# A change to a kernel

A Trainium2 kernel in raw Bass. Each change is traced through the code before it is run; then its result is given, and at the end why.

## The inputs

From the reference program:

~~~python
kernel_name = 'mk_gnn_ffn_d4_gnn_r8_4c58d2'
~~~

The reference program's inputs, by name, type and shape:

~~~text
x: float32 [6250, 256]
src: int32 [100000]
dst: int32 [100000]
edge_attr_64: float32 [100000, 64]
node_vec1: float32 [6250, 1]
L0_gnn_ln_gamma: float32 [256]
L0_gnn_ln_beta: float32 [256]
L0_gnn_Wq: float32 [256, 256]
L0_gnn_bq: float32 [256]
L0_gnn_Wk: float32 [256, 256]
L0_gnn_bk: float32 [256]
L0_gnn_Wv: float32 [256, 256]
L0_gnn_bv: float32 [256]
L0_gnn_Wskip: float32 [256, 256]
L0_gnn_bskip: float32 [256]
L0_ffn_gamma: float32 [256]
L0_ffn_beta: float32 [256]
L0_ffn_Wr: float32 [256, 8]
L0_ffn_br: float32 [8]
L0_ffn_W1: float32 [8, 256, 512]
L0_ffn_b1: float32 [8, 512]
L0_ffn_W2: float32 [8, 512, 256]
L0_ffn_b2: float32 [8, 256]
L1_gnn_w0: float32 [256, 256]
L1_gnn_w1: float32 [256, 256]
L1_ffn_W_gat: float32 [256, 16]
L1_ffn_att_src: float32 [4, 4]
L1_ffn_att_dst: float32 [4, 4]
L1_ffn_b_gat: float32 [16]
L1_ffn_ln_gamma: float32 [16]
L1_ffn_ln_beta: float32 [16]
L1_ffn_W1: float32 [4, 256, 512]
L1_ffn_b1: float32 [4, 512]
L1_ffn_W2: float32 [4, 512, 256]
L1_ffn_b2: float32 [4, 256]
L1_ffn_edge_index: int32 [2, 131072]
L2_gnn_W_self: float32 [256, 256]
L2_gnn_W_func: float32 [256, 256]
L2_gnn_W_att: float32 [1, 576]
L2_ffn_router_w: float32 [8, 256]
L2_ffn_w1: float32 [8, 256, 256]
L2_ffn_b1: float32 [8, 256]
L2_ffn_w2: float32 [8, 256, 256]
L2_ffn_b2: float32 [8, 256]
L3_gnn_weight: float32 [256, 256]
L3_gnn_attn_l: float32 [4, 64]
L3_gnn_attn_r: float32 [4, 64]
L3_ffn_gate_w: float32 [256, 8]
L3_ffn_gate_b: float32 [8]
L3_ffn_w1: float32 [8, 256, 1024]
L3_ffn_b1: float32 [8, 1024]
L3_ffn_w2: float32 [8, 1024, 256]
L3_ffn_b2: float32 [8, 256]
~~~

## The kernel

This version passes the check below. Parts that the changes do not touch are left out, as marked.

~~~python
from contextlib import ExitStack
import concourse.bass as bass
from concourse import mybir
F32 = mybir.dt.float32
BF16 = mybir.dt.bfloat16
I32 = mybir.dt.int32
U32 = mybir.dt.uint32
ALU = mybir.AluOpType
ACT = mybir.ActivationFunctionType
AX = mybir.AxisListType
ds = bass.ds
P = 128
N = 6250
D = 256
DC = D // P
T = -(-N // P)
LAST = N - (T - 1) * P
Q = 4
# ... lines 19 to 25 left out
    def sb(self, name, shape, dt=F32):
        return self.ctx.enter_context(self.nc.sbuf_tensor(f"{self.name}_{name}", shape, dt))
    def ps(self, name, shape, dt=F32):
        return self.ctx.enter_context(self.nc.psum_tensor(f"{self.name}_{name}", shape, dt))
# ... lines 30 to 49 left out
def steps(eng, n, stages, lead=4, tail=0, unroll=2, in_order=False):
    total = n + max(lag for lag, _ in stages)
    if not in_order:
        stages = sorted(stages, key=lambda s: -s[0])
    def emit(s, slot, peeled):
        turns = [fn(s - lag, (slot - lag) % unroll) for lag, fn in stages if not peeled or 0 <= s - lag < n]
        turns = [t for t in turns if t is not None]
        while turns:
            turns = [t for t in turns if next(t, turns) is not turns]
    rounds = max(0, (n - lead - tail) // unroll)
    for s in range(min(lead, total)):
        emit(s, s % unroll, True)
    if rounds:
        with eng.Fori(0, rounds) as i:
            for k in range(unroll):
                emit(i * unroll + (lead + k), (lead + k) % unroll, False)
    for s in range(lead + unroll * rounds, total):
        emit(s, s % unroll, True)
def fixed(q):
    return isinstance(q, int)
def wait_free(eng, sem, count, q, need=1):
    if not fixed(q) or count >= need:
        eng.wait_ge(sem, count)
# ... lines 73 to 107 left out
        sb = lambda n, s, dt: ctx.enter_context(nc.sbuf_tensor(f"{name}_{n}", s, dt))
        self.src = sb("src", [P, self.tiles], I32)
# ... lines 110 to 112 left out
def sort_edges(nc, core, L, src_d, dst_d, attr_d=None, watt_d=None):
    C, CC, TE = L.cols, L.chunk, L.tiles
    assert C % CC == 0 and L.edges % 2 == 0
    full, rest = L.edges // C, L.edges % C
    with Phase(nc, f"sort_{L.name}") as ph:
        src = ph.sb("src", [P, C], I32)
# ... lines 119 to 121 left out
        far = ph.sb("far", [P, C])
# ... lines 123 to 125 left out
        rows = ph.sb("rows", [P, C], I32)
# ... lines 127 to 147 left out
        listed, filled, d, placed, tot, colsum, colend, blksum, slots, nothing, staged, stored, attr_in, ewd = [
            ph.sem(n) for n in ("listed", "filled", "dve", "placed", "tot", "colsum", "colend", "blksum", "slots",
                                "nothing", "staged", "stored", "attr_in", "attr_done")]
# ... lines 151 to 163 left out
        with nc.Block() as block:
            @block.sync
            def _(sp):
# ... lines 167 to 185 left out
                sp.dma_start(fill[:].rearrange("p t k -> p (t k)"),
                             L.dram.rearrange("(p t) k -> p (t k)", p=P)).then_inc(slots, 16)
            @block.vector
            def _(dve):
                n = [0]
                def done(ins):
                    n[0] += 1
                    ins.then_inc(d, 1)
# ... lines 194 to 285 left out
                dve.tensor_copy(rows[:], rl[:]).then_inc(tot, 1)
                dve.wait_ge(slots, 17)
                dve.tensor_copy(L.src[:], fill[:, :, 0])
                dve.tensor_copy(L.dst[:], fillf[:, :, 1])
                if L.extra is not None:
                    dve.tensor_copy(L.extra[:], fillf[:, :, 2])
            @block.tensor
            def _(pe):
# ... lines 294 to 300 left out
                for k in range(nblk):
                    ins = pe.matmul(blk[:, k, 0:bw], core.ones[0:T, 0:1], cmp[:, k * bw:(k + 1) * bw],
                                    start=True, stop=True)
                ins.then_inc(blksum, 1)
            @block.scalar
            def _(act):
                act.wait_ge(tot, 4)
                def stage(q, par):
                    wait_free(act, freed[par], (q - par) * (8 * Q), q)
                    w = min(Q, C - Q * q) if fixed(q) else Q
                    act.copy(stage_rec[:, par, 0:4 * w], rec[:, ds(q * Q, w), :].rearrange("p c k -> p (c k)"))
                    act.copy(stage_row[:, par, 0:w], rows[:, ds(q * Q, w)]).then_inc(staged, 1)
                steps(act, cols_q, [(0, stage)], tail=1)
            @block.gpsimd
            def _(pool):
                pool.iota(slot_i[:], pattern=[[1, TE]], base=0, channel_multiplier=0).then_inc(slots, 1)
                pool.wait_ge(placed, 16)
                bound = pool.to_reg(P * TE - 1)
                def store(q, par):
# ... lines 320 to 322 left out
                    for j in range(w):
                        pool.indirect_dma_start(
                            L.dram, bass.IndirectOffsetOnAxis(ap=stage_row[:, par, j:j + 1], axis=0),
                            stage_rec[:, par, 4 * j:4 * j + 4], None,
                            bounds_check=bound, oob_is_err=False).then_inc(freed[par], 16)
                steps(pool, cols_q, [(0, store)], tail=1)
class Own:
# ... lines 330 to 334 left out
    def mark(self, ins):
        self.k += 1
        ins.then_inc(self.sem, 1)
# ... lines 338 to 340 left out
    def then(self, ins):
        self.mark(ins)
        self.eng.wait_ge(self.sem, self.first + self.k)
def copy_f(dve, out, in_):
    return dve.tensor_scalar(out, in_, 1.0, None, ALU.mult)
def rows_of(table, t, a=0, b=None):
    return table[ds(t * P, P), a:(table.shape[1] if b is None else b)]
def statistics(nc, core, inp, name):
    with Phase(nc, name) as ph:
        st = ph.sb("st", [P, T, 6])
# ... lines 351 to 355 left out
        with nc.Block() as block:
            @block.vector
            def _(dve):
                with dve.Fori(0, T) as t:
                    dve.bn_stats(st[:, ds(t, 1), :].rearrange("p o d -> p (o d)"),
# ... lines 361 to 363 left out
                o.then(dve.tensor_tensor(half[:], st[:, :, 1], st[:, :, 4], ALU.subtract))
                o.then(dve.tensor_scalar(half[:], half[:], 0.5, None, ALU.mult))
                o.then(dve.tensor_tensor(half[:], half[:], half[:], ALU.mult))
                o.then(dve.tensor_tensor(mean[:], st[:, :, 1], st[:, :, 4], ALU.add))
                o.then(dve.tensor_scalar(mean[:], mean[:], 0.5, None, ALU.mult))
                o.then(dve.tensor_tensor(ve[:], st[:, :, 2], st[:, :, 5], ALU.add))
# ... lines 370 to 384 left out
def normalize(nc, core, out, name, add=True):
    with Phase(nc, name) as ph:
        z_ready = ph.sem("z_ready")
        with nc.Block() as block:
            @block.scalar
            def _(act):
                def scale(t, par):
                    act.activation(out[:, ds(t, 1), :].rearrange("p o d -> p (o d)"),
                                   core.x[:, ds(t, 1), :].rearrange("p o d -> p (o d)"), ACT.Identity,
                                   bias=core.nmean[:, ds(t, 1)], scale=core.rstd[:, ds(t, 1)]).then_inc(z_ready, 1)
                steps(act, T, [(0, scale)])
            if add:
                @block.vector
                def _(dve):
# ... lines 399 to 402 left out
                    steps(dve, T, [(0, add_z)])
def load_transposed(nc, core, parts, name):
    with Phase(nc, name) as ph:
        raw = ph.sb("raw", [P, 2 * len(parts), D])
        tp = ph.ps("tp", [P, 2, 512])
        got, turned, copied = [ph.sem(n) for n in ("got", "turned", "copied")]
# ... lines 409 to 412 left out
        with nc.Block() as block:
            @block.sync
            def _(sp):
                for k, dst, w, r0, n in pieces:
                    sp.dma_start(raw[0:n, k, :], w[r0:r0 + n, :]).then_inc(got, 16)
            @block.tensor
            def _(pe):
                pe.wait_ge(got, 16 * len(pieces))
# ... lines 421 to 429 left out
            def _(act):
                i = 0
                for k, dst, w, r0, n in pieces:
                    for c in range(DC):
                        act.wait_ge(turned, i + 1)
                        act.copy(dst[:, c, r0:r0 + n], tp[:, i % 2, 0:n]).then_inc(copied, 1)
                        i += 1
def project(nc, core, name, inp, nout, w_loads, w_sb=None, bias_loads=(), affine=None, add_to_x=False,
            stores=(), keep_z=None, to_sbuf=(), att=(), att_loads=()):
    with Phase(nc, name) as ph:
        W = w_sb if w_sb is not None else ph.sb("w", [P, DC, nout])
# ... lines 441 to 445 left out
        ztp = ph.ps("ztp", [P, 2, 512])
        op = ph.ps("op", [P, 2, banks, 512])
        bias = ph.sb("bias", [P, nout]) if bias_loads else None
        gb = ph.sb("gb", [P, 2, D]) if affine else None
        attw = ph.sb("attw", [P, len(att), D]) if att else None
        prod = ph.sb("prod", [P, 2, D]) if att else None
        (loaded, z_raw, aff, z_ready, turned, zt_ready, out_done, evac, own_att, sbuf_done, xadd) = [
            ph.sem(n) for n in ("loaded", "z_raw", "affine", "z_ready", "turned", "zt_ready", "out_done", "evac",
                                "own_att", "sbuf_done", "xadd")]
        st = [ph.sem("stored0"), ph.sem("stored1")]
# ... lines 456 to 458 left out
        with nc.Block() as block:
            @block.sync
            def _(sp):
                def ld(dst, src):
                    sp.dma_start(dst, src).then_inc(loaded, 16)
# ... lines 464 to 466 left out
                for c0, v in bias_loads:
                    ld(bias[:, c0:c0 + v.shape[0]], v.rearrange("(o n) -> o n", o=1).to_broadcast([P, v.shape[0]]))
# ... lines 469 to 473 left out
                def store(t, par):
# ... lines 475 to 477 left out
                    for table, what, a, b, c0 in stores:
                        if isinstance(what, str):
                            src = zs[:, par, a:b] if what == "z" else osb[:, par, a:b]
                        else:
                            src = what[:, ds(t, 1), a:b].rearrange("p o d -> p (o d)")
                        sp.dma_start(rows_of(table, t, c0, c0 + b - a), src).then_inc(st[par], 16)
                if stores:
                    steps(sp, T, [(0, store)])
                    sp.wait_ge(st[0], per_store * ((T + 1) // 2))
                    sp.wait_ge(st[1], per_store * (T // 2))
            @block.scalar
            def _(act):
                def scale(t, par):
# ... lines 491 to 493 left out
                    if any(isinstance(s[1], str) and s[1] == "z" for s in stores):
                        wait_free(act, st[par], (t - par) * (per_store // 2), t)
                    act.activation(zs[:, par, :], inp[:, ds(t, 1), :].rearrange("p o d -> p (o d)"), ACT.Identity,
                                   bias=core.nmean[:, ds(t, 1)], scale=core.rstd[:, ds(t, 1)]).then_inc(z_raw, 1)
                def copy_t(t, par):
                    act.wait_ge(turned, t + 1)
                    wait_free(act, out_done, t - 1, t)
                    act.copy(zt[:, par].rearrange("p c k -> p (c k)"), ztp[:, par, 0:DC * P]).then_inc(zt_ready, 1)
                def to_sb(t, par):
                    act.wait_ge(evac, t + 1)
                    for k, (dst, c0) in enumerate(to_sbuf):
                        ins = act.copy(dst[:, ds(t, 1), :].rearrange("p o d -> p (o d)"),
                                       osb[:, par, c0:c0 + dst.shape[2]])
                    ins.then_inc(sbuf_done, 1)
                stages = [(0, scale), (1, copy_t)]
                if to_sbuf:
                    stages.append((2, to_sb))
                steps(act, T, stages)
            @block.tensor
            def _(pe):
                pe.wait_ge(loaded, 16 * n_loads[0])
                def turn(t, par):
                    pe.wait_ge(zsem, (t + 1) * zper)
                    wait_free(pe, zt_ready, t - 1, t)
                    for c in range(DC):
                        ins = pe.transpose(ztp[:, par, c * P:(c + 1) * P], zs[:, par, c * P:(c + 1) * P],
                                           core.ident[:])
                    ins.then_inc(turned, 1)
                def multiply(t, par):
                    pe.wait_ge(zt_ready, t + 1)
                    wait_free(pe, evac, t - 1, t)
                    for b in range(banks):
                        for c in range(DC):
                            ins = pe.matmul(op[:, par, b, 0:bw], zt[:, par, c, :], W[:, c, b * bw:(b + 1) * bw],
                                            start=(c == 0), stop=(c == DC - 1))
                    ins.then_inc(out_done, 1)
                steps(pe, T, [(0, turn), (1, multiply)])
            @block.vector
            def _(dve):
# ... lines 533 to 536 left out
                def finish_z(t, par):
# ... lines 538 to 542 left out
                    ins = None
                    zq = zs[:, par, :].unsqueeze(1)
                    if add_to_x:
                        ins = dve.tensor_tensor(core.x[:, ds(t, 1), :], core.x[:, ds(t, 1), :], zq, ALU.add)
                    if keep_z is not None:
                        ins = copy_f(dve, keep_z[:, ds(t, 1), :], zq)
                    if ins is not None:
                        ins.then_inc(xadd, 1)
                def evacuate(t, par):
                    dve.wait_ge(out_done, t + 1)
                    if stores:
                        wait_free(dve, st[par], (t - par) * (per_store // 2), t)
                    if to_sbuf:
                        wait_free(dve, sbuf_done, t - 1, t)
                    src = op[:, par, :, 0:bw]
                    dst = osb[:, par, :].rearrange("p (b w) -> p b w", b=banks)
                    if bias is not None:
                        dve.tensor_tensor(dst, src, bias[:].rearrange("p (b w) -> p b w", b=banks),
                                          ALU.add).then_inc(evac, 1)
                    else:
                        dve.tensor_copy(dst, src).then_inc(evac, 1)
                    if att:
                        oa.at(t)
                        dve.wait_ge(evac, t + 1)
                        for k, (dst, c0, heads, width) in enumerate(att):
                            wait_free(dve, own_att, oa.first + (2 * k - 2), t, 1)
                            a = prod[:, k % 2, 0:heads * width]
                            oa.then(dve.tensor_tensor(a, osb[:, par, c0:c0 + heads * width],
                                                      attw[:, k, 0:heads * width], ALU.mult))
                            oa.mark(dve.tensor_reduce(dst[:, ds(t, 1), :].rearrange("p o d -> p (o d)"),
# ... lines 573 to 578 stand in the diff
                                bounds_check=bound, oob_is_err=False).then_inc(sem, 16)
def blocks_of(nc, engine, L, q):
    _, vals = nc.values_load_multi_w_load_instructions(L.block[0:1, ds(q * Q, Q)], engines=(engine,),
                                                       min_val=0, max_val=T - 1,
                                                       skip_runtime_bounds_check_because="made below T on chip")
    return vals
def edge_max(nc, core, L, name, heads, table, width, val, best, queries=None, extra=None, kept=None):
    H, W, dot = heads, width, queries is not None
    with Phase(nc, name) as ph:
        ix = ph.sb("ix", [P, G4, Q], I32)
        rows = ph.sb("rows", [P, G4, Q, W])
        parts = ph.sb("parts", [P, 2, P], BF16)
        rem = ph.sb("rem", [P, 2, Q * H])
        far = ph.sb("far", [P, G4, Q, P], BF16)
# ... lines 593 to 595 left out
        ptp = ph.ps("ptp", [P, P], BF16)
        mx = ph.ps("mx", [P, 4, 512])
        (made, ix_ready, taken, val_own, val_ready, parts_own, far_ready, pt_turned, pt_ready, mx_done, top_own,
         upd_own, s_ready, st_turned, st_ready, q_done, prod_own) = [ph.sem(n) for n in (
             "made", "ix_ready", "taken", "val_own", "val_ready", "parts_own", "far_ready", "pt_turned", "pt_ready",
# ... lines 601 to 607 stand in the diff
            prod = ph.sb("prod", [P, Q, W])
            stp = ph.ps("stp", [P, 2, Q, P], BF16)
            qe = ph.ps("qe", [P, Q, W])
        n = L.quads
        with nc.Block() as block:
            @block.gpsimd
            def _(pool):
                pool.memset(minus_far[:], -FAR).then_inc(made, 1)
                pool.memset(sel[:], 0.0).then_inc(made, 1)
                for k in range(3):
                    pool.wait_ge(made, k + 2)
                    pool.affine_select(out=sel[:], in_=sel[:], compare_op=ALU.not_equal, fill=1.0,
                                       base=-k * Q * H, pattern=[[-1, Q * H], [0, P]],
                                       channel_multiplier=1).then_inc(made, 1)
                bound = pool.to_reg(N - 1)
                def gather(q, slot):
# ... lines 624 to 636 stand in the diff
                    act.copy(st[:, slot % 2], stp[:, slot % 2]).then_inc(st_ready, 1)
                def copy_pt(q, slot):
                    act.wait_ge(pt_turned, q + 1)
                    wait_free(act, mx_done, (q - 1) * Q, q)
                    act.copy(pt[:, slot % 2, :], ptp[:]).then_inc(pt_ready, 1)
# ... lines 642 to 651 stand in the diff
                def turn_s(q, slot):
                    pe.wait_ge(s_ready, q + 1)
                    wait_free(pe, st_ready, q - 1, q)
                    for j in range(Q):
                        ins = pe.transpose(stp[:, slot % 2, j, :], s4[:, slot, j, :], core.ident_b[:])
                    ins.then_inc(st_turned, 1)
                def query(q, slot):
                    b = blocks_of(nc, mybir.EngineType.PE, L, q)
                    pe.wait_ge(st_ready, q + 1)
                    wait_free(pe, prod_own, q, q)
                    for j in range(Q):
                        ins = pe.matmul(qe[:, j, :], st[:, slot % 2, j, :],
                                        queries[:, ds(b[j], 1), :].rearrange("p o d -> p (o d)"),
                                        start=True, stop=True)
                    ins.then_inc(q_done, 1)
                def turn_parts(q, slot):
                    pe.wait_ge(parts_own, (q + 1) * 5)
                    wait_free(pe, pt_ready, q, q)
                    pe.transpose(ptp[:], parts[:, slot % 2, :],
                                 core.ident_b[:]).then_inc(pt_turned, 1)
                def spread(q, slot):
                    pe.wait_ge(pt_ready, q + 1)
                    pe.wait_ge(far_ready, q + 1)
                    for j in range(Q):
                        if H == 1:
                            out = mx[:, slot % 2, j * P:(j + 1) * P]
                            if j == 0:
                                wait_free(pe, top_own, q - 1, q)
# ... lines 680 to 721 stand in the diff
                    op.at(q)
                    v = val[:, ds(q * Q, Q), :]
                    sh = lambda ap: ap.rearrange("p (q h) -> p q h", h=H)
                    hi, mid, lo = (sh(parts[:, slot % 2, k * Q * H:(k + 1) * Q * H]) for k in range(3))
                    r = sh(rem[:, slot % 2, :])
                    wait_free(dve, pt_turned, q - 1, q)
                    op.mark(copy_f(dve, hi, v))
# ... lines 729 to 740 left out
                def update(q, slot):
                    b = blocks_of(nc, mybir.EngineType.DVE, L, q)
# ... lines 743 to 749 left out
                    for j in range(Q + (H > 1)):
# ... lines 751 to 755 left out
                        k = j - (H > 1)
                        if k >= 0:
                            dve.wait_ge(top_own, q + 1 if H == 1 else q * Q + (k + 1))
                            wait_free(dve, upd_own, q * Q + k, q)
# ... lines 760 to 767 stand in the diff
    HA = H * (2 if slope is not None else 1)
    R = W + H
# ... lines 770 to 776 stand in the diff
        got = [ph.gathered_sem(k) for k in range(G4)]
        if H:
            st = ph.sb("st", [P, 2, Q, P])
            wr = ph.sb("weighted", [P, 2, Q, R])
            e = ph.sb("e", [P, 2, Q, HA])
            stp = ph.ps("stp", [P, 2, Q, P])
            mep = ph.ps("mep", [P, 2, 512])
            st_turned, st_ready, me_done, e_own, ex_ready = [ph.sem(n) for n in (
                "st_turned", "st_ready", "me_done", "e_own", "ex_ready")]
            e_per = 5 if slope is not None else 1
        n = L.quads
        with nc.Block() as block:
            if kept is None:
                @block.gpsimd
                def _(pool):
                    bound = pool.to_reg(N - 1)
                    def gather(q, slot):
                        if H:
                            wait_free(pool, rows_used, q - (G4 - 1), q)
                        else:
# ... lines 797 to 809 stand in the diff
                    act.copy(st[:, slot % 2], stp[:, slot % 2]).then_inc(st_ready, 1)
                def expo(q, slot):
                    act.wait_ge(e_own, (q + 1) * e_per)
                    wait_free(act, out_done, (q - 1) * Q, q)
                    act.activation(wr[:, slot % 2, :, W:R], e[:, slot % 2, :, 0:H], ACT.Exp,
                                   scale=scale).then_inc(ex_ready, 1)
                stages = [(0, index)] * (kept is None)
# ... lines 817 to 823 stand in the diff
                    pe.wait_ge(s_ready, q + 1)
                    wait_free(pe, st_ready, q - 1, q)
                    for j in range(Q):
                        ins = pe.transpose(stp[:, slot % 2, j, :], s4[:, slot, j, :], core.ident[:])
                    ins.then_inc(st_turned, 1)
                def maxima(q, slot):
                    b = blocks_of(nc, mybir.EngineType.PE, L, q)
                    pe.wait_ge(st_ready, q + 1)
                    wait_free(pe, e_own, (q - 1) * e_per, q)
                    for j in range(Q):
                        ins = pe.matmul(mep[:, slot % 2, j * HA:(j + 1) * HA], st[:, slot % 2, j, :],
                                        ma[:, ds(b[j], 1), :].rearrange("p o d -> p (o d)"), start=True, stop=True)
                    ins.then_inc(me_done, 1)
                def collect(q, slot):
                    if H:
# ... lines 839 to 860 stand in the diff
                    yield
                    dve.wait_ge(me_done, q + 1)
                    wait_free(dve, ex_ready, q - 1, q)
                    oe.at(q)
# ... lines 865 to 879 left out
                                                         op0=ALU.mult, op1=ALU.max))
                        yield
                        oe.wait()
                        oe.mark(dve.tensor_tensor(mx, sc, mx, ALU.subtract))
# ... lines 884 to 891 stand in the diff
                    c = W // H
                    by_head = lambda ap: ap.rearrange("p q (h c) -> p q h c", h=H)
                    dve.tensor_tensor(by_head(r[:, :, 0:W]), by_head(src), bc(r[:, :, W:R], 3, [P, Q, H, c]),
                                      ALU.mult).then_inc(rows_used, 1)
                def add(q, slot):
                    b = blocks_of(nc, mybir.EngineType.DVE, L, q)
                    for j in range(Q):
                        dve.wait_ge(out_done, q * Q + (j + 1))
                        wait_free(dve, acc_own, q * Q + j, q)
                        a = acc[:, ds(b[j], 1), :]
# ... lines 902 to 910 stand in the diff
        tb = ph.sb("tb", [P, 2, table.shape[1]]) if table is not None else None
        v = ph.sb("v", [P, 2, D])
        den = ph.sb("den", [P, T, 2 * heads]) if heads else None
        has = ph.sb("has", [P, T, 2]) if select else None
        got = [ph.sem("got0"), ph.sem("got1")]
        own, pre = ph.sem("own"), ph.sem("pre")
        per = 1 + 2 * (heads > 0) + 2 * select
        with nc.Block() as block:
            if table is not None:
                @block.sync
                def _(sp):
                    def load(t, par):
                        wait_free(sp, own, (t - 1) * per, t)
                        sp.dma_start(tb[:, par, :], rows_of(table, t)).then_inc(got[par], 16)
                    steps(sp, T, [(0, load)])
            @block.vector
            def _(dve):
# ... lines 928 to 936 left out
                def tile(t, par):
# ... lines 938 to 940 left out
                    if heads:
# ... lines 942 to 946 left out
                        dve.wait_ge(got[par], (t - par) * 8 + 16)
# ... lines 948 to 956 left out
                steps(dve, T, [(0, tile)])
class Core:
    def __init__(self, nc, ctx):
        sb = lambda n, s, dt=F32: ctx.enter_context(nc.sbuf_tensor(n, s, dt))
# ... lines 961 to 966 left out
        self.ident_b = sb("ident_b", [P, P], BF16)
        self.ident4_b = sb("ident4_b", [P, 4, P], BF16)
# ... lines 969 to 971 left out
def load_x(nc, core, x):
    with Phase(nc, "load_x") as ph:
        zeroed, got = ph.sem("zeroed"), ph.sem("got")
        with nc.Block() as block:
# ... lines 976 to 979 left out
            def _(sp):
                sp.dma_start(core.x[:, 0:T - 1, :], x[0:(T - 1) * P, :].rearrange("(t p) d -> p t d", p=P)).then_inc(got, 16)
                sp.wait_ge(zeroed, 1)
                sp.dma_start(core.x[0:LAST, T - 1, :], x[(T - 1) * P:N, :]).then_inc(got, 16)
                sp.wait_ge(got, 32)
# ... lines 985 to 1000 left out
def layer0_gnn(nc, core, main, w):
# ... lines 1002 to 1004 left out
    with ExitStack() as ctx:
        sb = lambda n, s, dt=F32: ctx.enter_context(nc.sbuf_tensor(n, s, dt))
        best = sb("l0_best", [P, T, 4])
        score = sb("l0_score", [P, main.tiles, 4])
        acc = sb("l0_acc", [P, T, D + 4])
        queries = acc[:, :, 0:D]
        with nc.sbuf_tensor("l0_z", [P, T, D], F32) as z:
# ... lines 1012 to 1022 left out
        edge_max(nc, core, main, "l0_max", 4, keys, D, score, best, queries=queries)
        fill(nc, "l0_fill_acc", [(acc[:], 0.0)])
        edge_sum(nc, core, main, "l0_sum", acc, D, table=values, heads=4, val=score, ma=best, scale=0.125)
        finish_gnn(nc, core, "l0_finish", acc, 4, table=skip)
# ... lines 1027 to 1032 left out
        sb = lambda n, s, dt=F32: ctx.enter_context(nc.sbuf_tensor(f"{name}_{n}", s, dt))
# ... lines 1034 to 1037 left out
def route(nc, core, R, logits, mode, capacity=None):
    E, K, runs = R.E, R.K, R.runs
    with Phase(nc, f"{R.name}_route") as ph:
# ... lines 1041 to 1043 left out
        both = ph.sb("both", [P, T, E])
# ... lines 1045 to 1062 left out
        pre = ph.ps("pre", [P, T * E])
        totp = ph.ps("totp", [P, T * E])
# ... lines 1065 to 1168 left out
def dispatch(nc, core, R, z, sorted_rows):
    K, total = R.K, R.runs * S2
    with Phase(nc, f"{R.name}_put") as ph:
        zero = ph.sb("zero", [P, 2 * D])
        rows = ph.sb("rows", [P, G4, D])
        ix = ph.sb("ix", [P, G4, K], I32)
        zeroed, cleared, staged, taken = [ph.sem(n) for n in ("zeroed", "cleared", "staged", "taken")]
        put = [ph.gathered_sem(k) for k in range(G4)]
        with nc.Block() as block:
# ... lines 1178 to 1188 left out
            def _(act):
                def stage(t, slot):
                    wait_free(act, put[slot], (t - slot) * (16 * K // G4), t)
                    act.copy(ix[:, slot, :], R.put[:, ds(t, 1), :].rearrange("p o k -> p (o k)"))
                    act.copy(rows[:, slot, :], z[:, ds(t, 1), :].rearrange("p o d -> p (o d)")).then_inc(staged, 1)
                steps(act, T, [(0, stage)], unroll=G4)
            @block.gpsimd
            def _(pool):
                pool.wait_ge(cleared, 16)
                bound = pool.to_reg(total - 1)
# ... lines 1199 to 1207 left out
def experts(nc, core, R, sorted_rows, results, w1, b1, w2, b2, act_fn):
    E, _, HID = w1.shape
    HC = HID // P
    runs = R.runs
    with Phase(nc, f"{R.name}_ffn") as ph:
# ... lines 1213 to 1229 left out
        with nc.Block() as block:
# ... lines 1231 to 1259 left out
            def _(pe):
# ... lines 1261 to 1263 left out
                def turn(q, par):
                    pe.wait_ge(x_in[par], (q - par) * 8 + 16)
                    wait_free(pe, xt_ready, q - 1, q)
                    for h in range(2):
                        for c in range(DC):
                            ins = pe.transpose(xtp[:, par, c, h * P:(h + 1) * P], xs[:, par, h, c * P:(c + 1) * P],
                                               core.ident[:])
                    ins.then_inc(turned, 1)
                def up(q, par):
                    pe.wait_ge(xt_ready, q + 1)
                    pe.wait_ge(w1_in[par], (q - par) * 8 + 16)
                    for k in range(HC):
# ... lines 1276 to 1279 left out
                        for c in range(DC):
                            ins = pe.matmul(hp[:, k % 4, 0:S2], w1b[:, par, c, k * P:(k + 1) * P], xt[:, par, c, :],
                                            start=(c == 0), stop=(c == DC - 1))
                        ins.then_inc(h_done, 1)
                def down(q, par):
# ... lines 1285 to 1287 left out
                    for h in range(2):
                        for k in range(HC):
                            ins = pe.matmul(yp[:, par, h, :], ht[:, par, k, h * P:(h + 1) * P], w2b[:, par, k, :],
                                            start=(k == 0), stop=(k == HC - 1))
                    ins.then_inc(y_done, 1)
                steps(pe, runs, [(0, turn), (1, up), (2, down)])
            @block.scalar
            def _(act):
                act.wait_ge(b_turned, 1)
                act.copy(b1t[:], hp[:, 0, 0:E * HC]).then_inc(b_ready, 1)
                act.wait_ge(b_ready, 1)
                def activate(q, par):
# ... lines 1300 to 1302 left out
                    for k in range(HC):
                        act.wait_ge(h_done, q * HC + (k + 1))
                        act.activation(ht[:, par, k, :], hp[:, k % 4, 0:S2], act_fn,
                                       bias=b1t[:, ds(e * HC + k, 1)]).then_inc(ht_ready, 1)
# ... lines 1307 to 1319 left out
def combine(nc, core, R, results, products=None):
# ... lines 1321 to 1323 left out
    with Phase(nc, f"{R.name}_take") as ph:
        rows = ph.sb("rows", [P, G4, K, D])
        ix = ph.sb("ix", [P, G4, K], I32)
# ... lines 1327 to 1330 left out
        got = [ph.gathered_sem(k) for k in range(G4)]
        with nc.Block() as block:
            @block.scalar
            def _(act):
                def stage(t, slot):
                    wait_free(act, got[slot], (t - slot) * (16 * K // G4), t)
                    act.copy(ix[:, slot, :], R.take[:, ds(t, 1), :].rearrange("p o k -> p (o k)")).then_inc(staged, 1)
                steps(act, T, [(0, stage)], unroll=G4)
            @block.gpsimd
            def _(pool):
                bound = pool.to_reg(total - 1)
                def gather(t, slot):
# ... lines 1343 to 1345 left out
                    for k in range(K):
                        pool.indirect_dma_start(rows[:, slot, k, :], None, results,
                                                bass.IndirectOffsetOnAxis(ap=ix[:, slot, k:k + 1], axis=0),
                                                bounds_check=bound, oob_is_err=False).then_inc(got[slot], 16)
                steps(pool, T, [(0, gather)], unroll=G4)
            @block.vector
            def _(dve):
                o = Own(dve, own, K)
                def add(t, slot):
                    dve.wait_ge(got[slot], (t - slot) * (16 * K // G4) + 16 * K)
# ... lines 1356 to 1384 left out
def mixture(nc, core, name, logits, mode, k, z, w1, b1, w2, b2, act_fn, capacity=None):
    with ExitStack() as ctx:
        R = Routing(nc, ctx, name, w1.shape[0], k)
# ... lines 1388 to 1392 left out
        combine(nc, core, R, results, products=z if capacity is not None else None)
def layer0_ffn(nc, core, w):
    with ExitStack() as ctx:
        sb = lambda n, s, dt=F32: ctx.enter_context(nc.sbuf_tensor(n, s, dt))
# ... lines 1397 to 1404 left out
def layer1_gnn(nc, core, back, w):
    feats = nc.dram_tensor("l1_feats", [T * P, D], F32).ap()
    with nc.sbuf_tensor("l1_acc", [P, T, D], F32) as acc:
# ... lines 1408 to 1412 left out
def layer2_ffn(nc, core, w):
    with ExitStack() as ctx:
        sb = lambda n, s, dt=F32: ctx.enter_context(nc.sbuf_tensor(n, s, dt))
        z = sb("m2_z", [P, T, D])
        logits = sb("m2_logits", [P, T, 8])
        wr = sb("m2_router", [P, DC, 8])
# ... lines 1419 to 1426 left out
        sb = lambda n, s, dt=F32: ctx.enter_context(nc.sbuf_tensor(n, s, dt))
# ... lines 1428 to 1433 left out
def gat_self(nc, core, acc, ma, own_rows):
    H, C = 4, 4
# ... lines 1436 to 1457 left out
def gat_scores(nc, core, acc, scores, w):
    H, C = 4, 4
# ... lines 1460 to 1511 left out
def layer1_ffn(nc, core, gat, w):
    HE = 16
    table = nc.dram_tensor("gat_table", [T * P, 4 + HE], F32).ap()
    with ExitStack() as ctx:
        sb = lambda n, s, dt=F32: ctx.enter_context(nc.sbuf_tensor(n, s, dt))
# ... lines 1517 to 1522 left out
        with nc.sbuf_tensor("gat_kept", [P, gat.tiles, 4 + HE], F32) as kept:
# ... lines 1524 to 1534 left out
        with nc.sbuf_tensor("gat_z", [P, T, D], F32) as z:
# ... lines 1536 to 1549 left out
        sb = lambda n, s, dt=F32: ctx.enter_context(nc.sbuf_tensor(n, s, dt))
# ... lines 1551 to 1553 left out
        score = sb("l2_score", [P, main.tiles, 1])
# ... lines 1555 to 1567 left out
def layer3_gnn(nc, core, src_d, dst_d, w):
    H, C = 4, D // 4
    table = nc.dram_tensor("l3_table", [T * P, D + 4], F32).ap()
    left = nc.dram_tensor("l3_left", [T * P, 4], F32).ap()
    with ExitStack() as ctx:
        sb = lambda n, s, dt=F32: ctx.enter_context(nc.sbuf_tensor(n, s, dt))
# ... lines 1574 to 1581 left out
        with Phase(nc, "l3_mix") as ph:
            idx = ph.sb("idx", [P, T, 2], I32)
            ix = ph.sb("ix", [P, G4, 2], I32)
            rows = ph.sb("rows", [P, G4, D + 4])
# ... lines 1586 to 1589 left out
            prod = ph.sb("prod", [P, D])
            mixed = ph.sb("mixed", [P, 2, C])
            zeroed, listed, staged, taken, kept, own, ready, done, mix = [ph.sem(n) for n in (
                "zeroed", "listed", "staged", "taken", "kept", "own", "ready", "done", "mix")]
            got = [ph.gathered_sem(k) for k in range(G4)]
            with nc.Block() as block:
# ... lines 1596 to 1605 left out
                def _(act):
                    act.wait_ge(listed, 64)
                    def stage(t, slot):
                        wait_free(act, got[slot], (t - slot) * 8, t)
# ... lines 1610 to 1616 left out
                def _(pool):
                    bound = pool.to_reg(N - 1)
                    def gather(t, slot):
                        wait_free(pool, kept, t - 3, t)
                        pool.wait_ge(staged, t + 1)
                        pool.sem_inc(taken, 1)
                        pool.indirect_dma_start(rows[:, slot, :], None, table,
                                                bass.IndirectOffsetOnAxis(ap=ix[:, slot, 0:1], axis=0),
                                                bounds_check=bound, oob_is_err=False).then_inc(got[slot], 16)
                        pool.indirect_dma_start(lrow[:, slot, :], None, left,
                                                bass.IndirectOffsetOnAxis(ap=ix[:, slot, 1:2], axis=0),
                                                bounds_check=bound, oob_is_err=False).then_inc(got[slot], 16)
                    steps(pool, T, [(0, gather)], unroll=G4)
                @block.vector
                def _(dve):
                    dve.memset(idx[:], 0).then_inc(zeroed, 1)
                    def keep(t, slot):
                        dve.wait_ge(got[slot], (t - slot) * 8 + 32)
                        copy_f(dve, xt[:, ds(t, 1), :], rows[:, slot, 0:D].unsqueeze(1))
                        dve.tensor_tensor(alpha[:, ds(t, 1), :], lrow[:, slot, :].unsqueeze(1),
                                          rows[:, slot, D:D + H].unsqueeze(1), ALU.add).then_inc(kept, 1)
# ... lines 1638 to 1668 left out
        core = Core(nc, ctx)
# ... lines 1670 to 1706 left out
~~~

## The check

Each version is built for the chip and then run in the instruction-level simulator with its race detector on. The run must end, and the outputs must be finite and agree with the reference within bounds. A version can fail by a data race, a semaphore race, a deadlock, NaN or inf, wrong values, a read of memory that it has not written, or a refusal by the build. The simulator fills memory that was never written with NaN and refuses most reads of bytes that still belong to an earlier tile. The race detector takes semaphore waits and drains, with what follows from them, as order. Queue order serves between TensorE's matmuls and transposes, except in the row-tile case below; on another engine it does not order a compute instruction's write after an earlier compute instruction's read, whatever the distance. It also counts as data races, when nothing orders them, two engines on one PSUM bank and 32-partition quadrant, reads included; two matmuls from different row tiles of one tiling mode into one bank and quadrant; and two Pool instructions in which different Q7 cores both read or both write the same 16 partitions, the cores being counted from each operand's start partition. A wait on an engine's compute instruction covers its earlier compute instructions. Most reads of SBUF or PSUM bytes last written under another tensor's name are refused, padding included.

## Change 1, to the kernel above

~~~diff
--- before.py
+++ after.py
@@ -573,6 +573,7 @@
                                                       a.rearrange("p (h w) -> p h w", h=heads), AX.X, ALU.add))
                 steps(dve, T, [(0, finish_z), (1, evacuate)])
 G4 = 4
+S8 = 8
 def gather_quad(pool, table, ix, rows, sem, bound):
     for j in range(Q):
         pool.indirect_dma_start(rows[:, j, :], None, table, bass.IndirectOffsetOnAxis(ap=ix[:, j:j + 1], axis=0),
@@ -601,7 +602,7 @@
              "mx_done", "top_own", "upd_own", "s_ready", "st_turned", "st_ready", "q_done", "prod_own")]
         zeroed = ph.sem("zeroed")
         got = [ph.gathered_sem(k) for k in range(G4)]
-        s4 = ph.sb("s4", [P, G4, Q, P], BF16)
+        s4 = ph.sb("s4", [P, S8, Q, P], BF16)
         minus_far = ph.sb("minus_far", [P, 1])
         if dot:
             st = ph.sb("st", [P, 2, Q, P])
@@ -624,13 +625,13 @@
                     wait_free(pool, val_ready, q - (G4 - 1), q)
                     pool.wait_ge(ix_ready, q + 1)
                     pool.sem_inc(taken, 1)
-                    gather_quad(pool, table, ix[:, slot], rows[:, slot], got[slot], bound)
-                steps(pool, n, [(0, gather)], unroll=G4, lead=12)
+                    gather_quad(pool, table, ix[:, slot % G4], rows[:, slot % G4], got[slot % G4], bound)
+                steps(pool, n, [(0, gather)], unroll=S8, lead=16)
             @block.scalar
             def _(act):
                 def index(q, slot):
-                    wait_free(act, got[slot], (q - slot) * (16 * Q // G4), q)
-                    act.copy(ix[:, slot, :], L.src[:, ds(q * Q, Q)]).then_inc(ix_ready, 1)
+                    wait_free(act, got[slot % G4], (q - slot % G4) * (16 * Q // G4), q)
+                    act.copy(ix[:, slot % G4, :], L.src[:, ds(q * Q, Q)]).then_inc(ix_ready, 1)
                 def copy_st(q, slot):
                     act.wait_ge(st_turned, q + 1)
                     wait_free(act, q_done, q - 1, q)
@@ -642,10 +643,10 @@
                 def exclude(q, slot):
                     act.wait_ge(s_ready, q + 1)
                     wait_free(act, mx_done, (q - 3) * Q, q)
-                    act.activation(far[:, slot], s4[:, slot], ACT.Identity, bias=minus_far[:],
+                    act.activation(far[:, slot % G4], s4[:, slot], ACT.Identity, bias=minus_far[:],
                                    scale=FAR).then_inc(far_ready, 1)
                 act.wait_ge(made, 1)
-                steps(act, n, [(0, index)] + [(1, copy_st)] * dot + [(3, exclude), (5, copy_pt)], unroll=G4, lead=12)
+                steps(act, n, [(0, index)] + [(1, copy_st)] * dot + [(3, exclude), (5, copy_pt)], unroll=S8, lead=16)
             @block.tensor
             def _(pe):
                 pe.wait_ge(made, 5)
@@ -680,42 +681,43 @@
                         else:
                             out = mx[:, j, 0:H * P]
                             wait_free(pe, top_own, q * Q + (j - Q + 1), q)
-                        pe.matmul(out, far[:, slot, j, :], core.ident4_b[:, 0:H, :].rearrange("p h k -> p (h k)"),
+                        pe.matmul(out, far[:, slot % G4, j, :], core.ident4_b[:, 0:H, :].rearrange("p h k -> p (h k)"),
                                   start=True, stop=False, skip_group_check=True)
                         for h in range(H):
                             ins = pe.matmul(out[:, h * P:(h + 1) * P], sel[:, j * H + h, :], pt[:, slot % 2, :],
                                             start=False, stop=(h == H - 1), skip_group_check=True)
                         ins.then_inc(mx_done, 1)
-                steps(pe, n, [(1, turn_s), (2, query)] * dot + [(5, turn_parts), (6, spread)], unroll=G4, lead=12)
+                steps(pe, n, [(1, turn_s), (2, query)] * dot + [(5, turn_parts), (6, spread)], unroll=S8, lead=16,
+                      in_order=True)
             @block.vector
             def _(dve):
                 op = Own(dve, parts_own, 5)
                 dve.memset(parts[:], 0.0).then_inc(zeroed, 1)
                 dve.wait_ge(zeroed, 1)
                 def onehot(q, slot):
-                    wait_free(dve, far_ready, q - 3, q)
+                    wait_free(dve, far_ready, q - 7, q)
                     if dot:
-                        wait_free(dve, st_turned, q - 3, q)
+                        wait_free(dve, st_turned, q - 7, q)
                     dve.tensor_tensor(s4[:, slot], bc(core.row[:], 1, [P, Q, P]),
                                       bc(L.dst[:, ds(q * Q, Q)], 2, [P, Q, P]), ALU.is_equal).then_inc(s_ready, 1)
                 def score(q, slot):
-                    dve.wait_ge(got[slot], (q - slot) * (16 * Q // G4) + 16 * Q)
+                    dve.wait_ge(got[slot % G4], (q - slot % G4) * (16 * Q // G4) + 16 * Q)
                     out = val[:, ds(q * Q, Q), :]
                     if dot:
                         dve.wait_ge(q_done, q + 1)
-                        dve.tensor_tensor(prod[:], rows[:, slot], qe[:], ALU.mult).then_inc(prod_own, 1)
+                        dve.tensor_tensor(prod[:], rows[:, slot % G4], qe[:], ALU.mult).then_inc(prod_own, 1)
                         yield
                         dve.wait_ge(prod_own, q + 1)
                         dve.tensor_reduce(out, prod[:].rearrange("p q (h c) -> p q h c", h=H), AX.X,
                                           ALU.add).then_inc(val_ready, 1)
                     else:
                         if kept is not None:
-                            copy_f(dve, kept[:, ds(q * Q, Q), :], rows[:, slot]).then_inc(val_ready, 1)
+                            copy_f(dve, kept[:, ds(q * Q, Q), :], rows[:, slot % G4]).then_inc(val_ready, 1)
                         elif extra is not None:
-                            dve.tensor_tensor(out, rows[:, slot, :, 0:H],
+                            dve.tensor_tensor(out, rows[:, slot % G4, :, 0:H],
                                               extra[:, ds(q * Q, Q)].unsqueeze(2), ALU.add).then_inc(val_ready, 1)
                         else:
-                            copy_f(dve, out, rows[:, slot, :, 0:H]).then_inc(val_ready, 1)
+                            copy_f(dve, out, rows[:, slot % G4, :, 0:H]).then_inc(val_ready, 1)
                     yield
                 def split(q, slot):
                     dve.wait_ge(val_ready, q + 1)
@@ -760,8 +762,8 @@
                             m = best[:, ds(b[k], 1), :]
                             dve.tensor_tensor(m, m, top[:, k, :].unsqueeze(1), ALU.max).then_inc(upd_own, 1)
                             yield
-                steps(dve, n, [(1, onehot), (3, score), (4, split), (7, update)], lead=12,
-                      unroll=G4)
+                steps(dve, n, [(0, onehot), (3, score), (4, split), (7, update)], lead=16,
+                      unroll=S8)
 def edge_sum(nc, core, L, name, acc, width, table=None, kept=None, heads=0, val=None, ma=None, slope=None,
              scale=1.0):
     H, W = heads, width
@@ -770,7 +772,7 @@
     with Phase(nc, name) as ph:
         ix = ph.sb("ix", [P, G4, Q], I32)
         rows = ph.sb("rows", [P, G4, Q, W]) if kept is None else None
-        s4 = ph.sb("s4", [P, G4, Q, P])
+        s4 = ph.sb("s4", [P, S8, Q, P])
         o = ph.ps("o", [P, Q, 512])
         (ix_ready, taken, s_ready, out_done, acc_own, rows_used) = [ph.sem(n) for n in (
             "ix_ready", "taken", "s_ready", "out_done", "acc_own", "rows_used")]
@@ -797,13 +799,13 @@
                             wait_free(pool, out_done, (q - (G4 - 1)) * Q, q)
                         pool.wait_ge(ix_ready, q + 1)
                         pool.sem_inc(taken, 1)
-                        gather_quad(pool, table, ix[:, slot], rows[:, slot], got[slot], bound)
-                    steps(pool, n, [(0, gather)], unroll=G4, lead=8)
+                        gather_quad(pool, table, ix[:, slot % G4], rows[:, slot % G4], got[slot % G4], bound)
+                    steps(pool, n, [(0, gather)], unroll=S8, lead=8)
             @block.scalar
             def _(act):
                 def index(q, slot):
-                    wait_free(act, got[slot], (q - slot) * (16 * Q // G4), q)
-                    act.copy(ix[:, slot, :], L.src[:, ds(q * Q, Q)]).then_inc(ix_ready, 1)
+                    wait_free(act, got[slot % G4], (q - slot % G4) * (16 * Q // G4), q)
+                    act.copy(ix[:, slot % G4, :], L.src[:, ds(q * Q, Q)]).then_inc(ix_ready, 1)
                 def copy_st(q, slot):
                     act.wait_ge(st_turned, q + 1)
                     wait_free(act, me_done, q - 1, q)
@@ -817,7 +819,7 @@
                 if H:
                     stages += [(1, copy_st), (3, expo)]
                 if stages:
-                    steps(act, n, stages, unroll=G4, lead=8)
+                    steps(act, n, stages, unroll=S8, lead=8)
             @block.tensor
             def _(pe):
                 def turn_s(q, slot):
@@ -839,22 +841,22 @@
                         pe.wait_ge(rows_used, q + 1)
                     else:
                         pe.wait_ge(s_ready, q + 1)
-                        pe.wait_ge(got[slot], (q - slot) * (16 * Q // G4) + 16 * Q)
+                        pe.wait_ge(got[slot % G4], (q - slot % G4) * (16 * Q // G4) + 16 * Q)
                     for j in range(Q):
                         wait_free(pe, acc_own, q * Q + (j - Q + 1), q)
-                        rhs = wr[:, slot % 2, j, :] if H else rows[:, slot, j, :]
+                        rhs = wr[:, slot % 2, j, :] if H else rows[:, slot % G4, j, :]
                         ins = pe.matmul(o[:, j, 0:R], s4[:, slot, j, :], rhs, start=True, stop=True)
                         ins.then_inc(out_done, 1)
                 if H:
-                    steps(pe, n, [(2, maxima), (1, turn_s), (4, collect)], unroll=G4, lead=8, in_order=True)
+                    steps(pe, n, [(2, maxima), (1, turn_s), (4, collect)], unroll=S8, lead=8, in_order=True)
                 else:
-                    steps(pe, n, [(2, collect)], unroll=G4, lead=8)
+                    steps(pe, n, [(2, collect)], unroll=S8, lead=8)
             @block.vector
             def _(dve):
                 if H:
                     oe = Own(dve, e_own, e_per)
                 def onehot(q, slot):
-                    wait_free(dve, out_done, (q - 3) * Q, q)
+                    wait_free(dve, out_done, (q - 7) * Q, q)
                     dve.tensor_tensor(s4[:, slot], bc(core.row[:], 1, [P, Q, P]),
                                       bc(L.dst[:, ds(q * Q, Q)], 2, [P, Q, P]), ALU.is_equal).then_inc(s_ready, 1)
                 def exponent(q, slot):
@@ -884,8 +886,8 @@
                 def weigh(q, slot):
                     dve.wait_ge(ex_ready, q + 1)
                     if kept is None:
-                        dve.wait_ge(got[slot], (q - slot) * (16 * Q // G4) + 16 * Q)
-                        src = rows[:, slot]
+                        dve.wait_ge(got[slot % G4], (q - slot % G4) * (16 * Q // G4) + 16 * Q)
+                        src = rows[:, slot % G4]
                     else:
                         src = kept[:, ds(q * Q, Q), kept.shape[2] - W:]
                     r = wr[:, slot % 2]
@@ -902,9 +904,9 @@
                         dve.tensor_tensor(a, a, o[:, j, 0:R].unsqueeze(1), ALU.add).then_inc(acc_own, 1)
                         yield
                 if H:
-                    steps(dve, n, [(1, onehot), (2, exponent), (3, weigh), (5, add)], unroll=G4, lead=8)
+                    steps(dve, n, [(0, onehot), (2, exponent), (3, weigh), (5, add)], unroll=S8, lead=8)
                 else:
-                    steps(dve, n, [(1, onehot), (3, add)], unroll=G4, lead=8)
+                    steps(dve, n, [(0, onehot), (3, add)], unroll=S8, lead=8)
 def finish_gnn(nc, core, name, acc, heads, table=None, select=False):
     W = D
     with Phase(nc, name) as ph:
~~~

### Trace

1. The hunks, in order.
   - @573: new constant `S8 = 8`.
   - @601: `s4` in `edge_max` grows from G4=4 to 8 slots (BF16).
   - @624, @642: pool and act use `slot % G4` on `ix`, `rows`, `got`, `far`; `unroll=S8, lead=16`.
   - @680: `spread` reads `far[:, slot % G4]`; PE steps get `unroll=S8, lead=16` and `in_order=True`, so PE stage order changes. This touches `stp`, `qe`, `ptp`, `mx`.
   - @680 continued and @760: `onehot` waits on `q - 7`; `score` uses `slot % G4`; `onehot` lag goes from 1 to 0.
   - @770: `s4` in `edge_sum` has 8 slots (F32).
   - @797, @817: `slot % G4`, `unroll=S8`, lead still 8.
   - @839, @884, @902: `slot % G4`, `out_done` wait `(q - 7) * Q`, `onehot` lag 0.

2. Slot arithmetic. `emit` passes `(slot - lag) % unroll`. With lead 16 or 8 and unroll 8, the loop body starts at slot 0, and `s % unroll` after the loop agrees because `lead + unroll * rounds` is a multiple of 8. For q=13: slot 5, `slot % G4` = 1, `slot % 2` = 1. These equal 13%4 and 13%2, since 4 and 2 divide 8. The largest lag is 7 below lead 16 in `edge_max`, and 5 below lead 8 in `edge_sum`, so no negative index enters the `Fori`. Indexing closes.

3. `got` counts. `(q - slot % G4) * (16 * Q // G4) + 16 * Q` with Q=4 gives (q - q%4)*16 + 64. For q=0: 64. For q=5: slot 5, 5%4=1, (5-1)*16+64 = 128, which is two quads of four DMAs at 16 each on `got[1]`. `index(5)` waits for (5-1)*16 = 64, the gather of q=1 being done. Both are exact.

4. `s4` reuse in `edge_max`. Does `onehot(q)` overwrite a slot still being read? It replaces quad q-8. `far_ready >= q - 7` means `exclude(q-8)` is complete; `st_turned >= q - 7` means `turn_s(q-8)` is complete. For q=8 both counts are 1, hence quad 0 is finished. Without `dot`, `exclude` is the only reader. Readers wait on `s_ready >= q + 1`. Closed.

5. `far` still has 4 slots. `exclude(q)` keeps `wait_free(act, mx_done, (q - 3) * Q, q)`, so all four blocks of `spread(q-4)` are done. `exclude` and `spread` both use `slot % G4`. Closed.

6. `s4` reuse in `edge_sum`. `out_done >= (q - 7) * Q` equals the end of `collect(q-8)`; for q=8 it is 4. `turn_s(q-8)` is earlier on the PE than `collect(q-8)`, so the wait covers it. Closed.

7. Can the new orders deadlock? In PE step s of `edge_max` the order is now `turn_s(s-1)`, `query(s-2)`, `turn_parts(s-5)`, `spread(s-6)`.
   - `turn_s(s-1)` needs `onehot(s-1)`, now in DVE step s-1.
   - `query(s-2)` needs `copy_st(s-2)` of act step s-1, and `prod_own >= s-2`, from `score(s-3)` in DVE step s.
   - That `score` needs `query(s-3)`, PE step s-1; `update(s-7)` needs `spread(s-7)`, PE step s-1; `split(s-4)` needs `turn_parts(s-6)`, PE step s-1.
   - Act step s needs `turn_parts(s-5)` and `turn_s(s-1)` of PE step s, while PE step s needs only act step s-1.
   
   `onehot` has no `yield`, so it issues at the start of DVE step s, and its waits reach back to quad s-8. No cycle appears in the printed waits.

8. Space. `s4` grows by 4*4*128*2 = 4096 bytes per partition in `edge_max` and by 4*4*128*4 = 8192 in `edge_sum`. The total cannot be formed, as `Core` and `tiles` are in lines left out. In `l0_sum` the printed large items that do not depend on `tiles` are `acc` 49*260*4 = 50,960, x with 49*256*4 = 50,176 (the shape its loads imply), `rows` 16,384, `s4` 16,384, `wr` 8,320 and `st` 4,096, about 143 KiB against the roughly 208 KiB usable. Nothing printed shows an overflow.

9. PSUM under the new PE order. `stp = ph.ps("stp", [P, 2, Q, P], BF16)` holds 2*4*128*2 = 2048 bytes per partition, which is one bank's worth for both halves together. With `ptp` one bank, `mx` 8 KiB (four banks) and `qe` at W=256 taking 4 KiB (two banks), the eight banks fill exactly when each tensor starts at a bank, as the 512-column `mx` rows require. So the two halves of `stp` share one bank and all four quadrants. Who keeps the PE write of one half away from the act read of the other?

10. The writer is `pe.transpose(stp[:, slot % 2, j, :], ...)` in `turn_s(q)`, after `s_ready >= q + 1` and `wait_free(pe, st_ready, q - 1, q)`. The second wait covers `copy_st(q-2)`, the same half only. The reader is `act.copy(st[:, slot % 2], stp[:, slot % 2])` in `copy_st(q-1)`, the other half of the same bank. Nothing in `turn_s(q)` itself waits for `copy_st(q-1)`.

11. The old order was sorted by descending lag: `spread`, `turn_parts`, `query(s-2)`, `turn_s(s-1)`. There `query(s-2)` ran `pe.wait_ge(st_ready, q + 1)`, that is `copy_st(s-2)` complete, before `turn_s(s-1)`. With q = s-1 this is exactly `copy_st(q-1)`. The order of stages supplied the bank protection. `in_order=True` puts `turn_s` first and removes it.

12. First trips after the change. PE step 1: `turn_s(0)` writes half 0 and raises `st_turned` to 1; `query` is not due. PE step 2: `turn_s(1)` waits `s_ready >= 2`; its `wait_free` count is 0 and fixed, so it emits no wait. It then writes half 1. Meanwhile act, at its step 1, passes `st_turned >= 1` and reads half 0 in `copy_st(0)`. `onehot(1)` is at DVE step 1 and depends on neither, so `s_ready` can be 2 long before. The PE wait `st_ready >= 1` comes only afterwards, in `query(0)`.

13. Could another wait order them at a middle trip, say q=20 at PE step 21? PE step 20 ended with `spread(14)`, preceded by `query(18)` (`st_ready >= 19`, `copy_st(18)`), `turn_parts(15)` and `spread` itself (`pt_ready >= 15`, `copy_pt(14)` of act step 19; `far_ready >= 15`). `copy_st(19)` belongs to act step 20, later on the act queue than all of these. `s_ready >= 21` follows `onehot(20)`, whose waits reach only quad 12. DVE's `top_own` comes from `update` of quad 13. None follows `copy_st(19)`, so the pair is unordered on every trip.

14. The Trainium skill's PSUM page says that a TensorE write and a ScalarE access to one bank and quadrant collide even at disjoint columns; the check counts this as a data race. `l0_max` passes `queries=queries`, so `dot` is on and the path runs.

15. Remaining PSUM places. `qe` is guarded by `prod_own >= q`; `ptp` by `pt_ready >= q`. In `edge_sum`, `stp` is F32, 4 KiB, one bank per half, so the equivalent lookahead there is harmless; its PE order is unchanged.

16. Weighing: slots, counts, reuse distances and progress all hold. The reordered PE stages in the `dot` case let `turn_s(q)` write the bank that `copy_st(q-1)` reads, from q=1 on, with no ordering wait. The forecast is a PSUM bank conflict reported as a data race in `l0_max`.

Verdict before the run: it fails with a data race (chance of passing: 4 in 100).

### Result

The version failed with a data race.

~~~text
PsumBankConflict: PSUM bank conflict (core 0): Activation READ(l0_max_stp) and the earlier PE WRITE(l0_max_stp) both use PSUM bank 5, partitions 0-31, and nothing orders them: the earlier instruction is PE instruction #308 and engine Activation is only synchronized with PE instructions through #304.
Prior Instruction I-1916 :  PE Matmult out=[dt.bfloat16@l0_max_stp_set+896:[[1024, 128], [1, 128]]] in=[dt.bfloat16@ident_b_set:[[128, 128], [1, 128]], dt.bfloat16@l0_max_s4_set+896:[[4096, 128], [1, 128]]] start_tensor_calc=True stop_tensor_calc=True is_transpose=True tile_size=(128, 128) tile_position=(0, 0)  update:S[l0_max_st_turned]++1
Current Instruction I-1553 : ACT TensorCopy wait:S[l0_max_st_turned]>=1 out=[dt.float32@l0_max_st_set:[[1024, 128], [1, 512]]] in=[dt.bfloat16@l0_max_stp_set:[[1024, 128], [1, 512]]]  update:S[l0_max_st_ready]++1
~~~

## Trying a fix

Steps 9 to 13 found it: PE #308, output at +896, is the last transpose of `turn_s(1)`; Activation, at `st_turned>=1`, runs `copy_st(0)`, synchronized through #304, quad 0's last transpose. Removing `in_order=True` restores `query`'s `st_ready` wait before `turn_s`, without an extra wait.

~~~diff
--- before.py
+++ after.py
@@ -688,6 +688,5 @@
                                             start=False, stop=(h == H - 1), skip_group_check=True)
                         ins.then_inc(mx_done, 1)
-                steps(pe, n, [(1, turn_s), (2, query)] * dot + [(5, turn_parts), (6, spread)], unroll=S8, lead=16,
-                      in_order=True)
+                steps(pe, n, [(1, turn_s), (2, query)] * dot + [(5, turn_parts), (6, spread)], unroll=S8, lead=16)
             @block.vector
             def _(dve):
~~~

In step s, `query(s-2)` now waits for `st_ready >= s-1`, so `copy_st(s-2)` has finished before `turn_s(s-1)` writes the shared bank; this holds from the first trips to the tail. The eight `s4` slots and early `onehot` stay. No count or space changes, and the PE order is one that already made progress. The remaining risk is a fault hidden later, such as in `edge_sum` or in `update`'s left-out lines; it looks small. Chance of passing: 90 in 100.

The patched version passed the check.

The run confirms that the patched version passes the check; it was not run on a chip. The patch cures the fault: `query` again waits for ScalarE's copy before the next `turn_s` writes the shared bank. It gives up the changed PE stage order, in which `turn_s` went ahead of the other stages. The eight `s4` slots and the earlier `onehot` stay. The printed code shows no second place to mend.

## Why change 1 failed

The deciding rule, in the message and the Trainium skill's PSUM page, goes by bank and quadrant, disjoint columns included. That page measured a TensorE write against a ScalarE read as `PSUM_COLLISION`, with wrong data read; on a chip the copy could read wrong data whenever the two overlap (not run).

The trace in hindsight. The forecast before the first run was right. Steps 9 to 12 decided it and hold. Recounts agree: `(5-1)*16+64 = 128`, 4096 and 8192 bytes of growth, 1+1+4+2 = 8 banks, and `out_done` 4 at q=8. Step 8 left space open because declarations are left out; this version ran in the simulator, so the build found room. Step 9's packing, partly an assumption about bank starts, agrees with the single bank that the message names for `stp`. The patched version returns to the old order of the PE stages; the other lookahead changes ran through with it. No second fault appeared.

To carry over. When the stage order of one engine's software pipeline changes, check whether an earlier stage's wait was protecting PSUM data that share one bank and 32-partition quadrant, such as the two halves of `stp`, since a wait on one half does not order one engine's access to that half against another engine's access to the other that comes after the one waited for.
